# A change to a kernel

A Trainium2 kernel in raw Bass. Each change is traced through the code before it is run; then its result is given, and at the end why.

## The inputs

From the reference program:

~~~python
kernel_name = 'mk_gps_d1_gnn_r32_877eb1'
~~~

The reference program's inputs, by name, type and shape:

~~~text
x: float32 [625, 768]
src: int32 [10625]
dst: int32 [10625]
L0_gnn_W1s: float32 [768, 768]
L0_gnn_b1s: float32 [768]
L0_gnn_W1d: float32 [768, 768]
L0_gnn_b1d: float32 [768]
L0_gnn_attn1: float32 [8, 96]
L0_gnn_ln1_w: float32 [768]
L0_gnn_ln1_b: float32 [768]
L0_gnn_Wos: float32 [768, 768]
L0_gnn_bos: float32 [768]
L0_gnn_Wod: float32 [768, 768]
L0_gnn_bod: float32 [768]
L0_gnn_attno: float32 [1, 768]
L0_gnn_lno_w: float32 [768]
L0_gnn_lno_b: float32 [768]
L0_mix_qkv_w: float32 [2304, 768]
L0_mix_qkv_b: float32 [2304]
L0_mix_proj_w: float32 [768, 768]
L0_mix_proj_b: float32 [768]
L0_mix_proj_mat: float32 [256, 64]
L0_ffn_gate_weight: float32 [8, 768]
L0_ffn_gate_bias: float32 [8]
L0_ffn_w1: float32 [8, 512, 768]
L0_ffn_w2: float32 [8, 768, 512]
L0_ffn_w3: float32 [8, 512, 768]
L0_ffn_sw1: float32 [512, 768]
L0_ffn_sw2: float32 [768, 512]
L0_ffn_sw3: float32 [512, 768]
~~~

## The kernel

This version passes the check below. Parts that the changes do not touch are left out, as marked.

~~~python
from contextlib import ExitStack
import concourse.bass as bass
from concourse import mybir
ACT = mybir.ActivationFunctionType
ALU = mybir.AluOpType
AX = mybir.AxisListType
F32 = mybir.dt.float32
F32R = mybir.dt.float32r
F16 = mybir.dt.float16
I32 = mybir.dt.int32
N = 625
P = 125
T = N // P
D = 768
KC = D // 128
HALF = D // 2
# ... lines 17 to 28 left out
DX = D + HEADS1
MH = 12
MD = 64
# ... lines 32 to 38 stand in the diff
NB = (JOBS + 1) * BL
INTER = 512
IC = INTER // 128
# ... lines 42 to 44 left out
PIECE = 1536
def build(nc, x, src, dst, W1s, b1s, W1d, b1d, attn1, ln1_w, ln1_b, Wos, bos, Wod, bod, attno, lno_w,
          lno_b, qkv_wT, qk_bcols, v_brow, proj_wT, proj_b, proj_matT, gate_wT, gate_bias, moe_w, out):
    ctx = ExitStack()
    with ctx:
        def sem(name):
            return ctx.enter_context(nc.semaphore(name))
        def sb(name, shape, dt, stack=ctx):
            return stack.enter_context(nc.sbuf_tensor(name, shape, dt))
        def zone(tensors):
            with ExitStack() as here:
                return [sb(name, shape, dt, here) for name, shape, dt in tensors]
        def dram(name, shape, dt=F32):
            return nc.dram_tensor(name, shape, dt, kind="Internal").ap()
        WL = [DX, D + 1]
# ... lines 60 to 63 left out
        xf_rows = dram("xf_rows", (N, D))
        y_rows = dram("y_rows", (2 * N + 128, D))
        ident = sb("ident", [128, 128], F32)
        iota_i = sb("iota_i", [128, TP], I32)
# ... lines 68 to 87 left out
        qk_bias = sb("qk_bias", [128, 2 * KC], F32)
# ... lines 89 to 95 left out
        gate_w_raw = sb("gate_w_raw", [128, KC, 8], F32)
        gate_w_hi = sb("gate_w_hi", [128, KC, 8], F32R)
        gate_w_lo = sb("gate_w_lo", [128, KC, 8], F32R)
        ones_row = sb("ones_row", [1, P], F32)
        token_i = sb("token_i", [P, T, 2, 2], I32)
        token_f = sb("token_f", [P, T, 2, 2], F32)
        empty_i = sb("empty_i", [128, 1], I32)
# ... lines 103 to 109 left out
        numbers = sb("numbers", [P, 128], F32)
        job_count = sb("job_count", [P, 8], F32)
        job_end = sb("job_end", [P, 9], F32)
        job_cmp = sb("job_cmp", [P, JOBS + 1, 8], F32)
        job_expert_f = sb("job_expert_f", [P, JOBS + 1], F32)
        job_expert = sb("job_expert", [P, JOBS + 1], I32)
        jobs_i = sb("jobs_i", [P, 1], I32)
        blocks_f = sb("blocks_f", [P, T, 8], F32)
        list_block = sb("list_block", [P, T, 8], F32)
        before = sb("before", [P, T + 1, 8], F32)
        lower = sb("lower", [P, P], F32)
        ones = sb("ones", [P, P], F32)
        lst = sb("lst", [128, NB, 4], I32)
        gather_i = sb("gather_i", [128, BL], I32)
# ... lines 124 to 133 stand in the diff
        xt = sb("xt", [128, T * D], F32)
        xt_v = xt[:, 0:KC * N].rearrange("p (k n) -> p k n", k=KC)
        x2 = xt[0:P, :].rearrange("p (t d) -> p t d", t=T)
        (at,) = zone([("at", [128, 2, KC, TP], F32R)])
        mix_qt, mix_kt, mix_v, mix_kp, mix_kv = zone([
            ("mix_qt", [128, 2, N], F32), ("mix_kt", [128, 2, N], F32), ("mix_v", [P, 2, T, 2, MD + 1], F32),
# ... lines 140 to 147 stand in the diff
            ("wraw0", [128, KC, HALF], F32), ("wraw1", [128, KC, HALF], F32), ("fd_stage", [P, T, DX], F32)])
        ring_s, ring_d, hot_s, hot_d = zone([
            ("ring_s", [EP, G, DX], F32), ("ring_d", [EP, G, DX], F32),
            ("hot_s", [EP, G, TP], F16), ("hot_d", [EP, G, TP], F16)])
        _, mix_w, pmt, v_row, mix_out, mix_qp = zone([
            ("under_ring", [P, 2 * G * DX], F32), ("mix_w", [128, 2, KC, 3 * 128], F32),
            ("pmt", [128, MF], F32), ("v_row", [1, D], F32), ("mix_out", [P, T, MH, MD + 1], F32),
            ("mix_qp", [128, 2, 2, N], F32)])
        _, wraw9, wp8, wp9 = zone([
            ("under_ring2", [P, 2 * G * DX], F32), ("wraw9", [128, KC, HALF], F32),
            ("wp8", [128, 2, KC, HALF], F32R), ("wp9", [128, 2, KC, HALF], F32R)])
        wp, wraw = [wp0, wp1] * 4 + [wp8, wp9], [wraw0, wraw1] * 4 + [wraw8, wraw9]
        _, neg, elu_o_t, elu_m_t = zone([
            ("under_neg", [P, 6 * KC * HALF + T * DX], F32), ("neg", [128, NEG_W], F32),
            ("elu_o", [P, D], F32), ("elu_m", [P, D], F32)])
        dl2, dpt2, elu_o2, elu_m2 = zone([
            ("dl2", [P, T, N], F32), ("dpt2", [P, 4 * N], F32), ("elu_o2", [P, D], F32), ("elu_m2", [P, D], F32)])
        _, gnn, _, xf = zone([
            ("under_gnn", [P, 2 * G * DX], F32), ("gnn", [P, T, D], F32),
            ("under_xf", [P, 6 * 6 * INTER - 2 * G * DX - 2 * T * D], F32), ("xf", [P, T, D], F32)])
        (we,) = zone([("we", [128, 6, 6 * INTER], F32R)])
        _, eraw, silu = zone([("under_we", [128, 6 * 6 * INTER], F32), ("eraw", [128, 3, PIECE], F32),
                              ("silu", [128, 2, TP], F32)])
        (y_in,) = zone([("y_in", [P, T, 2, D], F32)])
        raws = [eraw[:, 0, :], eraw[:, 1, :], eraw[:, 2, :], raw3[:, :], raw4[:, :], raw5[:, :]]
        sb("zone_c", [128, 6 * 6 * INTER + 3 * PIECE + 2 * TP - T * D], F32)
        b1 = sb("b1", [P, T, D], F32)
        ps = ctx.enter_context(nc.psum_tensor("ps", [128, 8, 512], F32))
# ... lines 176 to 188 left out
        pool_turn = sem("pool_turn")
# ... lines 190 to 218 left out
        eraw_loaded = [sem(f"eraw_loaded{i}") for i in range(6)]
        dispatch_const, xf_stored = sem("dispatch_const"), sem("xf_stored")
        routed_ready, place_full, place_read = sem("routed_ready"), sem("place_full"), sem("place_read")
# ... lines 222 to 232 stand in the diff
        out_stored = sem("out_stored")
        step = sem("step")
        astep = sem("astep")
        def pt_psum(u):
            return ps[0:P, 2 * (u % 2):2 * (u % 2) + 2, :].rearrange("p a b -> p (a b)")[:, 512 - 4 * P:512 + P]
        def tr_psum(n, t):
            if n == 0:
                b = 2 * ((t + 2) % 4)
            elif n == 1:
                b = 6
            else:
                b = (0 if n == 3 else 4) + 2 * (t % 2)
            return (ps[:, b:b + 2, :].rearrange("p a b -> p (a b)")[:, 512 - 4 * P:512 + 2 * P]
# ... lines 246 to 267 stand in the diff
            return n * T + t + 1 if n < 2 else 2 * T + 2 * t + (n - 2) + 1
        block = ctx.enter_context(nc.Block())
        TABLE = 16 * len(PARTS) * T
# ... lines 271 to 281 left out
        def row(v):
            return v.rearrange("(a d) -> a d", a=1).to_broadcast([128, D])
        @block.sync
        def _(sp):
# ... lines 286 to 290 left out
            def load_half(q):
# ... lines 292 to 294 left out
                sp.dma_start(wraw[q][:, :, :], w.rearrange("(k p) n -> p k n", p=128)
                             [:, :, h * HALF:(h + 1) * HALF]).then_inc(raw_loaded[q % 2], 16)
# ... lines 297 to 369 left out
            sp.wait_ge(mix_full, mix_count("v", KC - 1, 0))
# ... lines 371 to 376 left out
            def load_piece(e, q, slot):
                sp.dma_start(raws[slot], moe_w[bass.ds(e, 1) if not isinstance(e, int) else slice(e, e + 1), q, :, :]
                             .rearrange("a p n -> (a p) n")).then_inc(eraw_loaded[slot], 16)
            def store_xf():
                for t in range(T):
                    sp.wait_ge(ln_done, 2 * T + t + 1)
                    for a, b in PARTS:
                        sp.dma_start(xf_rows[t * P + a:t * P + b, :], xf[a:b, t, :]).then_inc(xf_stored, 16)
            sp.wait_ge(xagain_used, 1)
            for q in range(6):
                if q == 3:
                    sp.wait_ge(agg_full[1], T)
# ... lines 389 to 417 stand in the diff
                                 .rearrange("(p j) d -> p j d", j=2)[a:b, :, :]).then_inc(y_loaded[t], 16)
            for t in range(T):
# ... lines 420 to 423 left out
        @block.gpsimd
        def _(pool):
            pool.memset(ident[:, :], 0.0).then_inc(const_ready, 1)
            pool.wait_ge(const_ready, 1)
            pool.affine_select(out=ident[:, :], in_=ident[:, :], compare_op=ALU.not_equal, fill=1.0, base=0,
# ... lines 429 to 442 left out
            def edges(l):
                def gather_src(t):
                    j = t % G
                    pool.indirect_dma_start(
                        out=ring_s[:, j, 0:WL[l]], out_offset=None, in_=table_src[l],
                        in_offset=bass.IndirectOffsetOnAxis(ap=src_i[:, t:t + 1], axis=0)).then_inc(gathered[j], 16)
                def gather_dst(t):
                    j = t % G
                    pool.indirect_dma_start(
                        out=ring_d[:, j, 0:WL[l]], out_offset=None, in_=table_dst[l],
                        in_offset=bass.IndirectOffsetOnAxis(ap=dst_i[:, t:t + 1], axis=0)).then_inc(gathered[j], 16)
                def scatter(t):
                    pool.indirect_dma_start(
                        out=dense_logits[l], out_offset=bass.IndirectOffsetOnAxis(ap=cell_i[:, t:t + 1], axis=0),
                        in_=logits[:, t, 0:HL[l]], in_offset=None).then_inc(scattered[t % W], 16)
# ... lines 458 to 472 left out
                        pool.wait_ge(scattered[t % W], scatters(l, t - W))
                    scatter(t)
# ... lines 475 to 508 stand in the diff
            def after(ins):
                ticks[0] += 1
# ... lines 511 to 515 left out
            def transposed_hi(n, t):
                cols = slice(t * P, (t + 1) * P)
                act.wait_ge(tr_full, n * T + t + 1)
                if n == 0:
                    act.copy(xt_v[:, :, cols], tr_psum(n, t))
                act.copy(at[:, 0, :, cols], tr_psum(n, t)).then_inc(tr_hi, 1)
            def weights_hi(qs):
                for q in qs:
# ... lines 524 to 526 left out
                    act.copy(wp[q][:, 0, :, :], wraw[q][:, :, :]).then_inc(w_hi, 1)
# ... lines 528 to 555 left out
            def dense(l):
# ... lines 557 to 576 left out
                for u in range(H * T + OUT_LAG[l] + (2 if l == 0 else 0)):
# ... lines 578 to 580 left out
                    if 0 <= v < H * T:
# ... lines 582 to 585 left out
                        act.copy(pt[:, m * N:(m + 1) * N], pt_psum(v)).then_inc(pt_copied[l], 1)
# ... lines 587 to 612 left out
            for n, (kind, r, h, i) in enumerate(MIX_STEPS):
# ... lines 614 to 618 left out
                if kind in ("q", "k"):
                    which, dstt = (0, mix_qt) if kind == "q" else (1, mix_kt)
                    c0, c1 = MIX_COLS[i]
                    last = act.activation(dstt[:, m, c0:c1], ps[:, b, 0:c1 - c0], ACT.Identity,
                                          bias=qk_bias[:, which * KC + r:which * KC + r + 1])
                elif kind == "v":
                    t0, t1 = (0, 4) if i == 0 else (4, T)
                    last = act.copy(mix_v[:, m, t0:t1, :, 0:MD],
                                    ps[0:P, b, 0:(t1 - t0) * 128].rearrange("p (t h d) -> p t h d", h=2, d=MD))
                elif kind == "kp":
                    t0, t1 = 2 * i, min(2 * i + 2, T)
                    last = features(mix_kp[:, h, t0:t1, :], ps[0:P, b, 0:(t1 - t0) * MF].rearrange("p (t m) -> p t m", m=MF))
                elif kind == "qp":
                    c0, c1 = MIX_COLS[i % 2]
                    last = features(mix_qp[:, h, i // 2, c0:c1], ps[:, b, 0:c1 - c0])
                elif kind == "kv":
                    last = act.copy(mix_kv[:, h, :, :], ps[:, b, 0:2 * (MD + 1)].rearrange("p (m d) -> p m d", m=2))
                else:
                    last = act.copy(mix_out[:, :, 2 * r + h, :], ps[0:P, b, 0:T * (MD + 1)].rearrange("p (t d) -> p t d", t=T))
# ... lines 638 to 643 left out
            act.copy(gate_w_hi[:, :, :], gate_w_raw[:, :, :]).then_inc(gw_hi, 1)
            def split_hi(g, qs):
                for q in qs:
                    if g is None:
                        act.wait_ge(eraw_loaded[q % 4], 16 * (q // 4 + 1))
                    else:
# ... lines 650 to 656 stand in the diff
            transposed_hi(3, 4)
            split_hi(None, (2, 3))
# ... lines 659 to 662 left out
            split_hi(None, (4, 5))
            for j in range(IC):
                a = 4 * (j % 2)
                act.wait_ge(up_full, j + 1)
                if j >= 2:
                    act.wait_ge(hid_lo, j - 1)
                act.activation(silu[:, j % 2, 0:314], ps[:, a, 0:314], ACT.Silu)
# ... lines 670 to 698 stand in the diff
            def after(ins):
                ticks[0] += 1
                ins.then_inc(step, 1)
                dve.wait_ge(step, ticks[0])
            def ln_stats(t, src):
                for h in range(2):
                    last = dve.bn_stats(stats[:, t, h, :], src[:, h * HALF:(h + 1) * HALF])
# ... lines 706 to 710 left out
            def normalise(t, src, dst):
                return dve.tensor_scalar(dst, src, mv[:, t, 0:1], rstd[:, t:t + 1], ALU.subtract, ALU.mult)
            def normalise_rows(t, v):
                after(dve.scalar_tensor_tensor(out=v, in0=v, scalar=mv[:, t, 0:1], in1=rows[0:P, 0, :],
                                               op0=ALU.subtract, op1=ALU.mult))
                return dve.scalar_tensor_tensor(out=v, in0=v, scalar=rstd[:, t:t + 1], in1=rows[0:P, 1, :],
                                                op0=ALU.mult, op1=ALU.add)
            def transposed_lo(n, t):
                cols = slice(t * P, (t + 1) * P)
                dve.wait_ge(tr_hi, n * T + t + 1)
                dve.tensor_tensor(at[:, 1, :, cols], tr_psum(n, t), at[:, 0, :, cols].bitcast(F32), ALU.subtract).then_inc(tr_lo, 1)
            def weights_lo(qs):
                for q in qs:
                    dve.wait_ge(w_hi, q + 1)
                    dve.tensor_tensor(wp[q][:, 1, :, :], wraw[q][:, :, :], wp[q][:, 0, :, :].bitcast(F32),
                                      ALU.subtract).then_inc(w_lo, 1)
            def products_out(q, dest, bias_row, name, attention=False, tiles=range(T)):
                h = q % 2
                dve.wait_ge(rows_loaded[name], 48 if name == "gat1" else 16)
                for t in tiles:
                    u = 5 * q + t
                    dve.wait_ge(mm_full, u + 1)
                    dve.tensor_tensor(dest[:, t, h * HALF:(h + 1) * HALF], ps[0:P, u % 4, 0:HALF],
                                      rows[0:P, bias_row, h * HALF:(h + 1) * HALF], ALU.add).then_inc(mm_used, 1)
# ... lines 735 to 773 left out
            dve.scalar_tensor_tensor(out=cell_i[:, :], in0=dst_f[:, :], scalar=float(N), in1=src_f[:, :],
                                     op0=ALU.mult, op1=ALU.add).then_inc(idx_ready, 1)
# ... lines 776 to 784 left out
            def scale_attention(l):
                dve.wait_ge(ext_ready, (2 * l + 2) * T)
                dve.tensor_scalar(rows[:, 2, :], rows[:, 2, :], 0.8, None, ALU.mult).then_inc(att_scaled, 1)
            def edge_sum(l, t):
                j = t % G
                dve.wait_ge(gathered[j], gathers(l, t))
                dve.tensor_tensor(ring_s[:, j, 0:WL[l]], ring_s[:, j, 0:WL[l]], ring_d[:, j, 0:WL[l]], ALU.add).then_inc(z_ready[l], 1)
            def edges_first():
# ... lines 793 to 796 left out
                def weigh(t):
                    dve.wait_ge(z_ready[0], t + 1)
                    v = ring_s[:, t % G, 0:D]
                    dve.scalar_tensor_tensor(out=v, in0=v, scalar=0.0, in1=rows[:, 2, :], op0=ALU.max, op1=ALU.mult).then_inc(mul_ready[0], 1)
                def heads(t):
                    dve.wait_ge(mul_ready[0], t + 1)
                    dve.tensor_reduce(head_sum[:, t % 2, :], ring_s[:, t % G, 0:D].rearrange("p (h d) -> p h d", h=HEADS1),
                                      AX.X, ALU.add).then_inc(sum_ready, 1)
                def total(t):
                    dve.wait_ge(sum_ready, t + 1)
                    dve.tensor_tensor(logits[:, t, :], head_sum[:, t % 2, :], ring_s[:, t % G, D:DX], ALU.add).then_inc(edge_done[0], 1)
# ... lines 808 to 819 left out
            def edges_second():
                def weigh(t):
                    dve.wait_ge(z_ready[1], t + 1)
                    j = t % G
                    dve.scalar_tensor_tensor(out=ring_d[:, j, 0:D], in0=ring_s[:, j, 0:D], scalar=0.0, in1=rows[:, 2, :],
                                             op0=ALU.max, op1=ALU.mult, accum_out=head_sum[:, t % 2, 0:1]).then_inc(mul_ready[1], 1)
                def total(t):
                    dve.wait_ge(mul_ready[1], t + 1)
                    dve.tensor_tensor(logits[:, t, 0:1], head_sum[:, t % 2, 0:1], ring_s[:, t % G, D:D + 1], ALU.add).then_inc(edge_done[1], 1)
# ... lines 829 to 836 left out
            def project():
                def divide():
# ... lines 839 to 841 left out
                    for t in range(T):
                        dve.tensor_tensor(b1[:, t, :].rearrange("p (h d) -> p h d", d=MD), mix_out[:, t, :, 0:MD],
                                          mix_rden[:, t, :].unsqueeze(2).to_broadcast([P, MH, MD]), ALU.mult).then_inc(mixo_done, 1)
# ... lines 845 to 852 left out
            def dense(l, dest):
# ... lines 854 to 861 left out
                def negate(c, h0=0, h1=H):
                    dve.tensor_scalar(mxv[:, c, h0:h1], mxv[:, c, h0:h1], -1.0, None, ALU.mult).then_inc(max_ready[l], 1)
# ... lines 864 to 946 left out
            def finish(c):
                o = gnn[:, c, :]
                ln_stats(c, o)
                ln_rstd(2, c)
                after(normalise_rows(c, o))
                after(dve.tensor_tensor(x2[:, c, :], x2[:, c, :], o, ALU.add))
                if c >= 2:
                    transposed_lo(3, c - 2)
                ln_stats(c, x2[:, c, :])
                ln_rstd(3, c)
                normalise(c, x2[:, c, :], xf[:, c, :]).then_inc(ln_done, 1)
# ... lines 958 to 973 left out
            dve.wait_ge(gw_hi, 1)
            dve.tensor_tensor(gate_w_lo[:, :, :], gate_w_raw[:, :, :], gate_w_hi[:, :, :].bitcast(F32), ALU.subtract).then_inc(gw_lo, 1)
# ... lines 976 to 987 stand in the diff
            split_lo(None, (2, 3))
            def cmp(o, a, b, op):
                after(dve.tensor_tensor(o, a, b, op))
            dve.wait_ge(gate_exp, 1)
            after(dve.tensor_scalar(gate_s[:, :, :], gate_s[:, :, :], 1.0, None, ALU.add))
            after(dve.reciprocal(gate_s[:, :, :], gate_s[:, :, :]))
            after(dve.tensor_tensor(gate_k[:, :, :], gate_s[:, :, :], gate_b[:, :].unsqueeze(1).to_broadcast([P, T, 8]), ALU.add))
            pairs = gate_k[:, :, :].rearrange("p t (g e) -> p t g e", e=2)
            after(dve.tensor_tensor(gate_g[:, :, :], pairs[:, :, :, 0], pairs[:, :, :, 1], ALU.add))
            def ranks(score, n):
                after(dve.memset(gate_r[:, :, 0:n], 0.0))
                for i in range(n):
# ... lines 1000 to 1005 left out
                    after(dve.tensor_tensor(gate_r[:, :, 0:n], gate_r[:, :, 0:n], gate_t[:, :, 0:n], ALU.add))
            ranks(gate_g, 4)
            after(dve.tensor_scalar(gate_t[:, :, 0:4], gate_r[:, :, 0:4], 2.0, -BIG, ALU.is_ge, ALU.mult))
            gt2 = gate_t[:, :, 0:4].unsqueeze(3).to_broadcast([P, T, 4, 2])
            after(dve.tensor_tensor(pairs, pairs, gt2, ALU.add))
            ranks(gate_k, 8)
            after(dve.tensor_scalar(gate_t[:, :, :], gate_r[:, :, :], 2.0, None, ALU.is_lt))
            after(dve.tensor_tensor(gate_s[:, :, :], gate_s[:, :, :], gate_t[:, :, :], ALU.mult))
            after(dve.tensor_reduce(gate_g[:, :, 0:1].rearrange("p t a -> p (t a)"), gate_s[:, :, :], AX.X, ALU.add))
            after(dve.tensor_scalar(gate_g[:, :, 0:1], gate_g[:, :, 0:1], 1e-6, None, ALU.add))
            after(dve.reciprocal(gate_g[:, :, 0:1], gate_g[:, :, 0:1]))
            after(dve.tensor_tensor(cw[:, :, 0:8], gate_s[:, :, :], gate_g[:, :, 0:1].to_broadcast([P, T, 8]), ALU.mult))
            dve.tensor_scalar(routed[:, :, :], gate_r[:, :, :], 2.0, None, ALU.is_lt).then_inc(routed_ready, 1)
            def entry(j, values, o):
                after(dve.tensor_scalar(step_f[:, :, :], gate_r[:, :, :], float(j), None, ALU.is_equal))
                after(dve.tensor_tensor(step_f[:, :, :], step_f[:, :, :], values, ALU.mult))
                after(dve.tensor_reduce(o, step_f[:, :, :], AX.X, ALU.add))
# ... lines 1023 to 1025 left out
            def places():
# ... lines 1027 to 1030 left out
                for t in range(T):
                    after(dve.tensor_tensor(before[:, t + 1, :], before[:, t, :], step_f[:, t, :], ALU.add))
                after(dve.tensor_scalar(job_count[:, :], before[:, T, :], 0.0, None, ALU.is_gt))
                for m in range(CAP, N, CAP):
                    after(dve.scalar_tensor_tensor(out=job_count[:, :], in0=before[:, T, :], scalar=float(m),
                                                   in1=job_count[:, :], op0=ALU.is_gt, op1=ALU.add))
                after(dve.memset(job_end[:, 0:1], 0.0))
                for e in range(ROUTED):
                    after(dve.tensor_tensor(job_end[:, e + 1:e + 2], job_end[:, e:e + 1], job_count[:, e:e + 1], ALU.add))
                after(dve.tensor_tensor(job_cmp[:, :, :], numbers[:, 0:JOBS + 1].unsqueeze(2).to_broadcast([P, JOBS + 1, 8]),
                                        job_end[:, 1:9].unsqueeze(1).to_broadcast([P, JOBS + 1, 8]), ALU.is_ge))
                after(dve.tensor_reduce(job_expert_f[:, :], job_cmp[:, :, :], AX.X, ALU.add))
                dve.tensor_copy(job_expert[:, :], job_expert_f[:, :])
                dve.tensor_copy(jobs_i[:, :], job_end[:, 8:9]).then_inc(jobs_ready, 1)
                after(dve.tensor_tensor(place[:, :, :], place[:, :, :], before[:, 0:T, :], ALU.add))
                after(dve.tensor_scalar(list_block[:, :, :], job_end[:, 0:8].unsqueeze(1).to_broadcast([P, T, 8]), float(BL), None, ALU.mult))
                after(dve.tensor_scalar(blocks_f[:, :, :], place[:, :, :], 128.0, None, ALU.is_ge))
                for m in range(256, N, 128):
                    after(dve.scalar_tensor_tensor(out=blocks_f[:, :, :], in0=place[:, :, :], scalar=float(m),
                                                   in1=blocks_f[:, :, :], op0=ALU.is_ge, op1=ALU.add))
                dve.scalar_tensor_tensor(out=place[:, :, :], in0=blocks_f[:, :, :], scalar=-128.0, in1=place[:, :, :],
                                         op0=ALU.mult, op1=ALU.add)
                after(dve.tensor_tensor(list_block[:, :, :], list_block[:, :, :], blocks_f[:, :, :], ALU.add))
# ... lines 1054 to 1060 left out
                for c in range(3):
                    v = (of_choice(2, NB) if c == 2 else
                         token_f[:, :, :, c].rearrange("p t j -> p (t j)").unsqueeze(2).to_broadcast([P, 2 * T, NB]))
                    last = dve.tensor_tensor(entries[:, :, :, c], block_hot[:, :, :], v, ALU.mult)
                last.then_inc(entries_ready, 1)
            def read_list():
                dve.wait_ge(list_full, 1)
                v = ps[:, 3, 400:400 + 3 * NB].rearrange("p (b c) -> p b c", c=3)
                dve.tensor_copy(lst[:, :, 0], v[:, :, 0])
                dve.tensor_copy(lst[:, :, 2].bitcast(F32), v[:, :, 2])
                after(dve.tensor_scalar(empty_row[:, :], v[:, :, 1], 0.0, empty_f[:, 0:1], ALU.is_equal, ALU.mult))
                dve.scalar_tensor_tensor(out=lst[:, :, 1], in0=v[:, :, 1], scalar=-1.0, in1=empty_row[:, :],
                                         op0=ALU.add, op1=ALU.add).then_inc(list_ready, 1)
            dve.wait_ge(xf_stored, 16 * len(PARTS) * T)
            split_lo(None, (4, 5))
            for j in range(IC):
                a = 4 * (j % 2) + 2
                dve.wait_ge(silu_done, j + 1)
                dve.tensor_tensor(silu[:, j % 2, 0:314], silu[:, j % 2, 0:314], ps[:, a, 0:314], ALU.mult)
                dve.tensor_tensor(silu[:, j % 2, 314:TP], silu[:, j % 2, 314:TP], ps[:, a + 1, 0:312], ALU.mult).then_inc(hid_f, 1)
                dve.wait_ge(hid_hi, j + 1)
                dve.tensor_tensor(hid[:, 1, j, :], silu[:, j % 2, :], hid[:, 0, j, :].bitcast(F32),
                                  ALU.subtract).then_inc(hid_lo, 1)
# ... lines 1084 to 1087 left out
            for u in range(10):
                if u in (0, 4):
                    split_lo(0, (0, 1) if u == 0 else (2, 3))
                t, h = u // 2, u % 2
# ... lines 1092 to 1125 stand in the diff
                    dve.tensor_tensor(x2[:, t, :], x2[:, t, :], y_in[:, t, j, :], ALU.add).then_inc(sum_done, 1)
                    if j == 0:
                        dve.wait_ge(sum_done, 2 * t + 1)
        @block.tensor
        def _(pe):
            def mm3(o, lt, r, start, stop):
                pe.matmul(o, lt(0), r(0), start=start, stop=False)
                pe.matmul(o, lt(0), r(1), start=False, stop=False)
                return pe.matmul(o, lt(1), r(0), start=False, stop=stop)
            def transposes(n, t, src):
# ... lines 1136 to 1142 left out
                elif n == 1:
                    pe.wait_ge(elu_min[0], 4)
                elif n == 3:
                    pe.wait_ge(pt_copied[1], T)
                for k in range(KC):
                    last = pe.transpose(tr_psum(n, t)[:, k, :], src[:, t, k * 128:(k + 1) * 128], ident[0:P, 0:P])
# ... lines 1149 to 1176 left out
            def count(j, start):
# ... lines 1178 to 1284 left out
            def gate_product(t):
                pe.wait_ge(tr_lo, 3 * T + t + 1)
                for k in range(KC):
                    last = mm3(ps[0:P, 7, t * 8:(t + 1) * 8], lambda s: at[:, s, k, t * P:(t + 1) * P],
                               lambda s: (gate_w_hi, gate_w_lo)[s][:, k, :], k == 0, k == KC - 1)
# ... lines 1290 to 1294 left out
                gate_product(t)
            transposes(3, 4, xf)
            gate_product(3)
# ... lines 1298 to 1304 stand in the diff
                if j >= 2:
                    pe.wait_ge(hid_f, j - 1)
                for m in range(2):
                    for n, (a, b_) in enumerate(((0, 314), (314, TP))):
# ... lines 1309 to 1311 left out
                        for k in range(KC):
                            last = mm3(ps[:, bank, 0:b_ - a], lambda s: w13[m][s][:, k, j * 128:(j + 1) * 128],
                                       lambda s: at[:, s, k, a:b_], k == 0, k == KC - 1)
                last.then_inc(up_full, 1)
                if j == 1:
                    pe.wait_ge(hid_f, 1)
                    pe.wait_ge(dispatch_const, 2)
                    pe.wait_ge(routed_ready, 1)
# ... lines 1320 to 1326 stand in the diff
                last = pe.matmul(ps[:, 3, 400:400 + 3 * NB], slot_hot[:, n, :], entries[:, n, :, :].rearrange("p b c -> p (b c)"),
                                 start=n == 0, stop=n == 2 * T - 1)
            last.then_inc(list_full, 1)
            for us in (range(4), range(4, 8), range(8, 10)):
                for k in range(IC):
                    if us[0] == 0:
                        pe.wait_ge(hid_lo, k + 1)
                    for u in us:
# ... lines 1335 to 1337 left out
                        if u >= 8 and k == 0:
                            pe.wait_ge(down_used, down_bank(u) + 1)
                        last = mm3(ps[0:P, down_bank(u), 0:HALF], lambda s: hid[:, s, k, t * P:(t + 1) * P],
                                   lambda s: w2v[s][:, k, h * HALF:(h + 1) * HALF], k == 0, k == IC - 1)
# ... lines 1342 to 1383 stand in the diff
    def features(r, h):
        return [("kp", r, h, i) for i in range(3)] + [("qp", r, h, i) for i in range(4)]
    steps = feed("q", 0) + feed("k", 0) + feed("v", 0)
    for r in range(KC):
# ... lines 1388 to 1401 left out
_ORDER = ['x', 'src', 'dst', 'W1s', 'b1s', 'W1d', 'b1d', 'attn1', 'ln1_w', 'ln1_b', 'Wos', 'bos', 'Wod', 'bod',
          'attno', 'lno_w', 'lno_b', 'qkv_wT', 'qk_bcols', 'v_brow', 'proj_wT', 'proj_b', 'proj_matT', 'gate_wT',
          'gate_bias', 'moe_w']
def lay_out(inputs):
# ... lines 1406 to 1410 left out
    g['x'], g['src'], g['dst'] = a['x'], a['src'], a['dst']
# ... lines 1412 to 1443 left out
~~~

## The check

Each version is built for the chip and then run in the instruction-level simulator with its race detector on. The run must end, and the outputs must be finite and agree with the reference within bounds. A version can fail by a data race, a semaphore race, a deadlock, NaN or inf, wrong values, a read of memory that it has not written, or a refusal by the build. The simulator fills memory that was never written with NaN and refuses most reads of bytes that still belong to an earlier tile.

## Change 1, to the kernel above

~~~diff
--- before.py
+++ after.py
@@ -32,7 +32,7 @@
 MF = 256
 EXPERTS = 9
 ROUTED = EXPERTS - 1
-CAP = 256
+CAP = 128
 BL = CAP // 128
 JOBS_MIN = -(-2 * N // CAP) // 2 * 2
 JOBS = -(-((2 * N + ROUTED * (CAP - 1)) // CAP) // 2) * 2
@@ -124,10 +124,10 @@
         scatter_i = sb("scatter_i", [128, BL], I32)
         counts, rows = zone([("counts", [P, T, N], F32), ("rows", [128, 4, D], F32)])
         (hid,) = zone([("hid", [128, 2, IC, TP], F32R)])
-        hid_s, raw4, raw5, y_1 = zone([("hid_s", [128, 2, IC, CAP], F32R), ("raw4", [128, PIECE], F32),
-                                       ("raw5", [128, PIECE], F32), ("y_1", [128, D], F32)])
+        hid_t, hid_rows, raw4, raw5, y_sb = zone([("hid_t", [128, 2, IC, CAP], F32R), ("hid_rows", [128, INTER], F32),
+                                                   ("raw4", [128, PIECE], F32), ("raw5", [128, PIECE], F32), ("y_sb", [128, D], F32)])
         sb("zone_d", [128, T * N + 4 * D], F32)
-        raw3, xg = zone([("raw3", [128, PIECE], F32), ("xg", [128, BL, D], F32)])
+        raw3, xg = zone([("raw3", [128, PIECE], F32), ("xg", [128, D], F32)])
         _, slot_hot, entries = zone([("under_hot", [128, PIECE], F32), ("slot_hot", [P, 2 * T, 128], F32), ("entries", [P, 2 * T, NB, 3], F32)])
         fs = sb("fs", [P, T, DX], F32)
         (wraw8,) = zone([("wraw8", [128, KC, HALF], F32)])
@@ -140,8 +140,7 @@
             ("mix_kp", [P, 2, T, MF], F32), ("mix_kv", [128, 2, 2, MD + 1], F32)])
         dl1 = zone([("dl_a", [P, N * 8], F32), ("dl_b", [P, N * 8], F32), ("de_a", [P, 8, N], F32),
                     ("de_b", [P, 8, N], F32), ("under_raw", [P, 2 * KC * TP - 5000 + 1], F32), ("dpt", [P, 4 * N], F32)])
-        atg0, atg1, y_0 = zone([("atg0", [128, 2, KC, CAP], F32R), ("atg1", [128, 2, KC, CAP], F32R), ("y_0", [128, D], F32)])
-        atg, y_sb = [atg0, atg1], [y_0, y_1]
+        (atg,) = zone([("atg", [128, 2, KC, CAP], F32R)])
         sb("zone_a", [128, 2 * KC * TP], F32)
         wp0, wp1, wraw0, wraw1, fd_stage = zone([
             ("wp0", [128, 2, KC, HALF], F32R), ("wp1", [128, 2, KC, HALF], F32R),
@@ -222,11 +221,11 @@
         jobs_ready, entries_ready, list_full, list_ready = (sem(n) for n in ("jobs_ready", "entries_ready", "list_full", "list_ready"))
         landed = sem("landed")
         gather_i_ready, scatter_i_ready = sem("gather_i_ready"), sem("scatter_i_ready")
-        xg_loaded = [sem(f"xg_loaded{i}") for i in range(BL)]
+        xg_loaded, ht_full = sem("xg_loaded"), sem("ht_full")
         tg_full, tg_hi, tg_lo, w1_used = sem("tg_full"), sem("tg_hi"), sem("tg_lo"), sem("w1_used")
         y_loaded = [sem(f"y_loaded{t}") for t in range(T)]
         sum_done = sem("sum_done")
-        e_hi, e_lo = sem("e_hi"), sem("e_lo")
+        up_hi, up_lo, w2_hi, w2_lo = (sem(n) for n in ("up_hi", "up_lo", "w2_hi", "w2_lo"))
         up_full, silu_done, hid_f, hid_hi, hid_lo = (sem(n) for n in
             ("up_full", "silu_done", "hid_f", "hid_hi", "hid_lo"))
         down_full, down_used = sem("down_full"), sem("down_used")
@@ -246,22 +245,24 @@
                     .rearrange("p (k n) -> p k n", k=KC))
         def first(g):
             return isinstance(g, int) and g == 0
-        def jobs(eng, start, body):
+        def jobs(eng, start, body, finish):
             start()
             for g in range(2):
-                body(g, g)
+                body(g)
             with eng.Fori(1, JOBS_MIN // 2) as m:
                 for parity in range(2):
-                    body(2 * m + parity, parity)
+                    body(2 * m + parity)
             eng.wait_ge(jobs_ready, 1)
             count = eng.value_load(jobs_i[0:1, 0:1], min_val=JOBS_MIN, max_val=JOBS)
             with eng.Fori(JOBS_MIN // 2, JOBS // 2) as m:
                 for parity in range(2):
                     with eng.If(count > 2 * m + parity):
-                        body(2 * m + parity, parity)
-        def tg_psum(b):
-            return (ps[:, 4 + 2 * b:6 + 2 * b, :].rearrange("p a b -> p (a b)")[:, 1024 - D:1024]
+                        body(2 * m + parity)
+            finish(count+1)
+        def tg_psum():
+            return (ps[:, 2:4, :].rearrange("p a b -> p (a b)")[:, 1024 - D:1024]
                     .rearrange("p (k n) -> p k n", k=KC))
+        HT_BANK, DOWN_BANKS = 4, (5, 6)
         def down_bank(u):
             return u if u < 8 else u - 6
         def ln_count(n, t):
@@ -389,29 +390,36 @@
                 if q == 4:
                     store_xf()
                 if q >= 4:
-                    sp.wait_ge(e_lo, q - 3)
+                    sp.wait_ge(up_lo, q - 3)
                 load_piece(ROUTED, q, q % 4)
             def load_pieces(g, qs):
                 at_job = slice(g, g + 1) if isinstance(g, int) else bass.ds(g, 1)
                 e = sp.value_load(job_expert[0:1, at_job], min_val=0, max_val=ROUTED)
                 for q in qs:
-                    if not isinstance(g, int):
-                        sp.wait_ge(e_lo, 6 * g + q + 1)
-                    elif q < 4:
-                        sp.wait_ge(e_lo, (5, 6, 3, 4)[q])
+                    if q >= 4:
+                        if not first(g):
+                            sp.wait_ge(w2_lo, 2 * g + q - 3)
+                    elif not first(g):
+                        sp.wait_ge(up_lo, 4 * g + q + 1)
+                    elif q < 2:
+                        sp.wait_ge(w2_lo, q + 1)
+                    else:
+                        sp.wait_ge(up_lo, q + 1)
                     load_piece(e, q, q)
+            def load_job(g):
+                load_pieces(g + 1, range(4))
+                load_pieces(g, (4, 5))
             sp.wait_ge(jobs_ready, 1)
             load_pieces(0, range(4))
             sp.wait_ge(down_full, 10)
-            load_pieces(0, (4, 5))
+            load_job(0)
             with sp.Fori(1, JOBS_MIN) as g:
-                load_pieces(g, range(6))
+                load_job(g)
             count = sp.value_load(jobs_i[0:1, 0:1], min_val=JOBS_MIN, max_val=JOBS)
             with sp.Fori(JOBS_MIN, JOBS) as g:
                 with sp.If(count > g):
-                    load_pieces(g, range(6))
-            load_pieces(count, range(4))
-            sp.wait_ge(landed, 16 * BL * count)
+                    load_job(g)
+            sp.wait_ge(landed, 16 * count)
             for t in range(T):
                 for a, b in PARTS:
                     sp.dma_start(y_in[a:b, t, :, :], y_rows[2 * P * t:2 * P * (t + 1), :]
@@ -475,34 +483,35 @@
             edges(0)
             edges(1)
             def gather_tokens(g):
-                blocks = slice(BL * g, BL * g + BL) if isinstance(g, int) else bass.ds(BL * g, BL)
-                pool.tensor_copy(gather_i[:, :], lst[:, blocks, 0]).then_inc(gather_i_ready, 1)
+                block = slice(g, g + 1) if isinstance(g, int) else bass.ds(g, 1)
+                pool.tensor_copy(gather_i[:, :], lst[:, block, 0]).then_inc(gather_i_ready, 1)
                 pool.wait_ge(gather_i_ready, g + 1)
-                for b in range(BL):
-                    pool.sem_inc(pool_turn, 1)
-                    pool.indirect_dma_start(
-                        out=xg[:, b, :], out_offset=None, in_=xf_rows,
-                        in_offset=bass.IndirectOffsetOnAxis(ap=gather_i[:, b:b + 1], axis=0)).then_inc(xg_loaded[b], 16)
+                pool.sem_inc(pool_turn, 1)
+                pool.indirect_dma_start(
+                    out=xg[:, :], out_offset=None, in_=xf_rows,
+                    in_offset=bass.IndirectOffsetOnAxis(ap=gather_i[:, 0:1], axis=0)).then_inc(xg_loaded, 16)
+            def scatter_rows(g):
+                if not first(g):
+                    pool.wait_ge(landed, 16 * g)
+                pool.tensor_copy(scatter_i[:, :], lst[:, bass.ds(g, 1), 1]).then_inc(scatter_i_ready, 1)
+                pool.wait_ge(scatter_i_ready, g + 1)
+                pool.wait_ge(down_used, 2 * g + 12)
+                pool.sem_inc(pool_turn, 1)
+                pool.indirect_dma_start(
+                    out=y_rows, out_offset=bass.IndirectOffsetOnAxis(ap=scatter_i[:, 0:1], axis=0),
+                    in_=y_sb[:, :], in_offset=None).then_inc(landed, 16)
             def start():
                 pool.wait_ge(list_ready, 1)
                 pool.wait_ge(xf_stored, 16 * len(PARTS) * T)
                 gather_tokens(0)
-            def body(g, parity):
-                pool.wait_ge(tg_full, BL * g + BL)
+            def body(g):
+                pool.wait_ge(tg_full, g + 1)
                 gather_tokens(g + 1)
                 if not first(g):
-                    pool.wait_ge(landed, 16 * BL * g)
-                pool.tensor_copy(scatter_i[:, :], lst[:, bass.ds(BL * g, BL), 1]).then_inc(scatter_i_ready, 1)
-                pool.wait_ge(scatter_i_ready, g + 1)
-                for b in range(BL):
-                    pool.wait_ge(down_used, 4 * g + 10 + 2 * b + 2)
-                    if b > 0:
-                        pool.wait_ge(landed, 16 * BL * g + 16 * b)
-                    pool.sem_inc(pool_turn, 1)
-                    pool.indirect_dma_start(
-                        out=y_rows, out_offset=bass.IndirectOffsetOnAxis(ap=scatter_i[:, b:b + 1], axis=0),
-                        in_=y_sb[b][:, :], in_offset=None).then_inc(landed, 16)
-            jobs(pool, start, body)
+                    scatter_rows(g - 1)
+            def finish(count):
+                scatter_rows(count - 1)
+            jobs(pool, start, body, finish)
         @block.scalar
         def _(act):
             ticks = [0]
@@ -650,7 +659,7 @@
                         act.wait_ge(eraw_loaded[q], 16 * g + 16 * (3, 3, 2, 2, 1, 1)[q])
                     src = raws[q % 4 if g is None else q]
                     m, h = q // 2, q % 2
-                    act.copy(we[:, 2 * m, h * PIECE:(h + 1) * PIECE], src).then_inc(e_hi, 1)
+                    act.copy(we[:, 2 * m, h * PIECE:(h + 1) * PIECE], src).then_inc(up_hi if q < 4 else w2_hi, 1)
             dense(1)
             split_hi(None, (0, 1))
             transposed_hi(3, 3)
@@ -670,29 +679,32 @@
                 act.activation(silu[:, j % 2, 314:TP], ps[:, a + 1, 0:312], ACT.Silu).then_inc(silu_done, 1)
                 act.wait_ge(hid_f, j + 1)
                 act.copy(hid[:, 0, j, :], silu[:, j % 2, :]).then_inc(hid_hi, 1)
-            def tokens_hi(g, parity):
-                for b in range(BL):
-                    act.wait_ge(tg_full, BL * g + b + 1)
-                    act.copy(atg[parity][:, 0, :, b * 128:(b + 1) * 128], tg_psum(b)).then_inc(tg_hi, 1)
+            def tokens_hi(g):
+                act.wait_ge(tg_full, g + 1)
+                act.copy(atg[:, 0, :, :], tg_psum()).then_inc(tg_hi, 1)
+            def hidden_hi(g):
+                act.wait_ge(ht_full, g + 1)
+                act.wait_ge(down_full, 2 * g + 10)
+                act.copy(hid_t[:, 0, :, :], ps[:, HT_BANK, :].rearrange("p (j n) -> p j n", j=IC)).then_inc(hid_hi, 1)
             def start():
                 act.wait_ge(up_full, IC)
                 split_hi(0, range(4))
-                tokens_hi(0, 0)
-            def body(g, parity):
-                act.wait_ge(down_full, 4 * g + 10)
-                split_hi(g, (4, 5))
+                tokens_hi(0)
+            def body(g):
+                if not first(g):
+                    hidden_hi(g - 1)
                 act.wait_ge(w1_used, g + 1)
                 split_hi(g + 1, (0, 1))
-                for j in range(IC):
-                    if j == IC - 2:
-                        tokens_hi(g + 1, 1 - parity)
-                    act.wait_ge(up_full, 4 * g + IC + j + 1)
-                    act.wait_ge(hid_lo, 4 * g + IC + j - 1)
-                    act.activation(silu[:, j % 2, 0:CAP], ps[:, j, 0:CAP], ACT.Silu).then_inc(silu_done, 1)
-                    act.wait_ge(hid_f, 4 * g + IC + j + 1)
-                    act.copy(hid_s[:, 0, j, :], silu[:, j % 2, 0:CAP]).then_inc(hid_hi, 1)
+                act.wait_ge(up_full, g + IC + 1)
+                act.wait_ge(hid_f, g + IC)
+                act.activation(silu[:, 0, 0:INTER], ps[:, 0, :], ACT.Silu).then_inc(silu_done, 1)
+                tokens_hi(g + 1)
                 split_hi(g + 1, (2, 3))
-            jobs(act, start, body)
+                act.wait_ge(down_full, 2 * g + 10)
+                split_hi(g, (4, 5))
+            def finish(count):
+                hidden_hi(count - 1)
+            jobs(act, start, body, finish)
         @block.vector
         def _(dve):
             ticks = [0]
@@ -976,12 +988,15 @@
             dense(1, gnn)
             def split_lo(g, qs):
                 for q in qs:
-                    dve.wait_ge(e_hi, q + 1 if g is None else 6 * g + 6 + q + 1)
+                    if q < 4:
+                        dve.wait_ge(up_hi, q + 1 if g is None else 4 * g + q + 5)
+                    else:
+                        dve.wait_ge(w2_hi, q - 3 if g is None else 2 * g + q - 1)
                     src = raws[q % 4 if g is None else q]
                     m, h = q // 2, q % 2
                     part = slice(h * PIECE, (h + 1) * PIECE)
                     dve.tensor_tensor(we[:, 2 * m + 1, part], src, we[:, 2 * m, part].bitcast(F32),
-                                      ALU.subtract).then_inc(e_lo, 1)
+                                      ALU.subtract).then_inc(up_lo if q < 4 else w2_lo, 1)
             split_lo(None, (0, 1))
             transposed_lo(3, 3)
             transposed_lo(3, 4)
@@ -1092,34 +1107,39 @@
                 dve.wait_ge(down_full, u + 1)
                 dve.tensor_tensor(x2[:, t, h * HALF:(h + 1) * HALF], x2[:, t, h * HALF:(h + 1) * HALF],
                                   ps[0:P, down_bank(u), 0:HALF], ALU.add).then_inc(down_used, 1)
-            def tokens_lo(g, parity):
-                for b in range(BL):
-                    cols = slice(b * 128, (b + 1) * 128)
-                    dve.wait_ge(tg_hi, BL * g + b + 1)
-                    dve.tensor_tensor(atg[parity][:, 1, :, cols], tg_psum(b), atg[parity][:, 0, :, cols].bitcast(F32),
-                                      ALU.subtract).then_inc(tg_lo, 1)
+            def tokens_lo(g):
+                dve.wait_ge(tg_hi, g + 1)
+                dve.tensor_tensor(atg[:, 1, :, :], tg_psum(), atg[:, 0, :, :].bitcast(F32), ALU.subtract).then_inc(tg_lo, 1)
+            def hidden_lo(g):
+                dve.wait_ge(hid_hi, g + IC + 1)
+                dve.tensor_tensor(hid_t[:, 1, :, :], ps[:, HT_BANK, :].rearrange("p (j n) -> p j n", j=IC),
+                                  hid_t[:, 0, :, :].bitcast(F32), ALU.subtract).then_inc(hid_lo, 1)
+            def weighted(g):
+                if not first(g):
+                    dve.wait_ge(landed, 16 * g)
+                w = lst[:, bass.ds(g, 1), 2].bitcast(F32)
+                for h in range(2):
+                    dve.wait_ge(down_full, 2 * g + h + 11)
+                    dve.tensor_scalar(y_sb[:, h * HALF:(h + 1) * HALF], ps[:, DOWN_BANKS[h], 0:HALF], w, None, ALU.mult).then_inc(down_used, 1)
             def start():
-                tokens_lo(0, 0)
-            def body(g, parity):
-                split_lo(g, (4, 5))
+                tokens_lo(0)
+            def body(g):
+                if not first(g):
+                    hidden_lo(g - 1)
                 split_lo(g + 1, (0, 1))
-                for j in range(IC):
-                    if j == IC - 2:
-                        tokens_lo(g + 1, 1 - parity)
-                    dve.wait_ge(silu_done, 4 * g + IC + j + 1)
-                    v = silu[:, j % 2, 0:CAP]
-                    dve.tensor_tensor(v, v, ps[:, j, CAP:2 * CAP], ALU.mult).then_inc(hid_f, 1)
-                    dve.wait_ge(hid_hi, 4 * g + IC + j + 1)
-                    dve.tensor_tensor(hid_s[:, 1, j, :], v, hid_s[:, 0, j, :].bitcast(F32), ALU.subtract).then_inc(hid_lo, 1)
+                dve.wait_ge(silu_done, g + IC + 1)
+                if not first(g):
+                    dve.wait_ge(ht_full, g)
+                dve.tensor_tensor(hid_rows[:, :], silu[:, 0, 0:INTER], ps[:, 1, :], ALU.mult).then_inc(hid_f, 1)
+                tokens_lo(g + 1)
                 split_lo(g + 1, (2, 3))
                 if not first(g):
-                    dve.wait_ge(landed, 16 * BL * g)
-                for u in range(4):
-                    b, h = u // 2, u % 2
-                    w = lst[:, bass.ds(BL * g + b, 1), 2].bitcast(F32)
-                    dve.wait_ge(down_full, 4 * g + 10 + u + 1)
-                    dve.tensor_scalar(y_sb[b][:, h * HALF:(h + 1) * HALF], ps[:, 4 + u, 0:HALF], w, None, ALU.mult).then_inc(down_used, 1)
-            jobs(dve, start, body)
+                    weighted(g - 1)
+                split_lo(g, (4, 5))
+            def finish(count):
+                hidden_lo(count - 1)
+                weighted(count - 1)
+            jobs(dve, start, body, finish)
             for t in range(T):
                 dve.wait_ge(y_loaded[t], 16 * len(PARTS))
                 for j in range(2):
@@ -1298,7 +1318,7 @@
             gate_product(4).then_inc(gate_full, 1)
             w13 = [[we[:, 2 * m + s, :].rearrange("p (k i) -> p k i", i=INTER) for s in range(2)] for m in range(2)]
             w2v = [we[:, 4 + s, :].rearrange("p (k d) -> p k d", d=D) for s in range(2)]
-            pe.wait_ge(e_lo, 4)
+            pe.wait_ge(up_lo, 4)
             for j in range(IC):
                 if j == 1:
                     pe.wait_ge(gate_exp, 1)
@@ -1320,7 +1340,7 @@
                     rt = routed[:, :, :].rearrange("p t e -> p (t e)")
                     pe.matmul(ps[0:P, 3, 320:360], lower[:, :], rt, start=True, stop=True)
                     pe.matmul(ps[0:P, 3, 360:400], ones[:, :], rt, start=True, stop=True).then_inc(place_full, 1)
-            pe.wait_ge(e_lo, 6)
+            pe.wait_ge(w2_lo, 2)
             pe.wait_ge(hid_f, IC - 1)
             pe.wait_ge(entries_ready, 1)
             for n in range(2 * T):
@@ -1342,42 +1362,49 @@
                         if k == IC - 1:
                             last.then_inc(down_full, 1)
             def transpose_tokens(g):
-                for b in range(BL):
-                    pe.wait_ge(xg_loaded[b], 16 * g + 16)
-                    for k in range(KC):
-                        last = pe.transpose(tg_psum(b)[:, k, :], xg[:, b, k * 128:(k + 1) * 128], ident[:, :])
-                    last.then_inc(tg_full, 1)
+                pe.wait_ge(xg_loaded, 16 * g + 16)
+                if not first(g):
+                    pe.wait_ge(tg_lo, g)
+                for k in range(KC):
+                    last = pe.transpose(tg_psum()[:, k, :], xg[:, k * 128:(k + 1) * 128], ident[:, :])
+                last.then_inc(tg_full, 1)
+            def up(m):
+                for k in range(KC):
+                    last = mm3(ps[:, m, :], lambda s: atg[:, s, k, :], lambda s: w13[m][s][:, k, :], k == 0, k == KC - 1)
+                return last
+            def transpose_hidden(g):
+                pe.wait_ge(hid_f, g + IC + 1)
+                for j in range(IC):
+                    last = pe.transpose(ps[:, HT_BANK, j * 128:(j + 1) * 128], hid_rows[:, j * 128:(j + 1) * 128], ident[:, :])
+                last.then_inc(ht_full, 1)
+            def down(g):
+                pe.wait_ge(w2_lo, 2 * g + 4)
+                pe.wait_ge(hid_lo, g + IC + 1)
+                pe.wait_ge(down_used, 2 * g + 10)
+                for h in range(2):
+                    for k in range(IC):
+                        last = mm3(ps[:, DOWN_BANKS[h], 0:HALF], lambda s: hid_t[:, s, k, :],
+                                   lambda s: w2v[s][:, k, h * HALF:(h + 1) * HALF], k == 0, k == IC - 1)
+                    last.then_inc(down_full, 1)
             def start():
                 pe.wait_ge(down_used, 10)
                 transpose_tokens(0)
-            def up(g, parity, m, j):
-                for k in range(KC):
-                    last = mm3(ps[:, j, m * CAP:(m + 1) * CAP], lambda s: w13[m][s][:, k, j * 128:(j + 1) * 128],
-                               lambda s: atg[parity][:, s, k, :], k == 0, k == KC - 1)
-                return last
-            def body(g, parity):
-                pe.wait_ge(e_lo, 6 * g + 6 + 2)
-                pe.wait_ge(tg_lo, BL * g + BL)
-                for j in range(IC):
-                    last = up(g, parity, 0, j)
-                last.then_inc(w1_used, 1)
-                pe.wait_ge(e_lo, 6 * g + 6 + 4)
-                for j in range(IC):
-                    if j == IC - 2:
-                        pe.wait_ge(down_used, 4 * g + 10)
-                        transpose_tokens(g + 1)
-                    up(g, parity, 1, j).then_inc(up_full, 1)
-                pe.wait_ge(e_lo, 6 * g + 6 + 6)
-                pe.wait_ge(tg_lo, BL * g + 2 * BL)
-                for k in range(IC):
-                    pe.wait_ge(hid_lo, 4 * g + IC + k + 1)
-                    for u in range(4):
-                        b, h = u // 2, u % 2
-                        last = mm3(ps[:, 4 + u, 0:HALF], lambda s: hid_s[:, s, k, b * 128:(b + 1) * 128],
-                                   lambda s: w2v[s][:, k, h * HALF:(h + 1) * HALF], k == 0, k == IC - 1)
-                        if k == IC - 1:
-                            last.then_inc(down_full, 1)
-            jobs(pe, start, body)
+            def body(g):
+                pe.wait_ge(up_lo, 4 * g + 6)
+                pe.wait_ge(tg_lo, g + 1)
+                pe.wait_ge(hid_f, g + IC)
+                up(0).then_inc(w1_used, 1)
+                if not first(g):
+                    transpose_hidden(g - 1)
+                pe.wait_ge(up_lo, 4 * g + 8)
+                up(1).then_inc(up_full, 1)
+                transpose_tokens(g + 1)
+                if not first(g):
+                    down(g - 1)
+            def finish(count):
+                transpose_hidden(count - 1)
+                down(count - 1)
+            jobs(pe, start, body, finish)
 def mixer_steps():
     def feed(kind, r):
         return [(kind, r, 0, i) for i in range(2)] if r < KC else []
~~~

### Trace

1. Hunks in order.
 - CAP 256→128, so BL=1. JOBS_MIN = 10, JOBS = 18 (2266//128 = 17, rounded up to even), NB = 19.
 - Zone under `zone_d`: `hid_t`, `hid_rows`, `raw4`, `raw5`, one `y_sb`. `xg` becomes [128, D]. One `atg`.
 - Semaphores: one `xg_loaded`, new `ht_full`; `e_hi/e_lo` split into `up_hi/up_lo` and `w2_hi/w2_lo`.
 - `jobs` gains `finish`, called as `finish(count+1)`; parity is gone. `tg_psum` moves to banks 2-3, HT_BANK is 4, DOWN_BANKS are 5 and 6.
 - sync: `load_job`, new wait counts. gpsimd: scatter one job late. scalar, vector, tensor: hidden transpose and down product one job late.

2. Space. The `hid_t` zone holds 1024+512+1536+1536+768 = 5376 floats, inside zone_d (625*5+3072 = 6197). `atg` takes 2*6*128 = 1536 floats, inside zone_a. `raw3`+`xg` is 2304 floats; the neighbouring zone is 1536+1280+10*19*3 = 3386, less than the former 1536+1280+780. PSUM list columns 400 to 457 fit bank 3. `before`, `job_cmp` and `numbers[:, 0:19]` fit their shapes. `silu[:, 0, 0:512]` fits TP, which is above 314. Closed.

3. Does the moved zone overwrite live `hid`? `raw4`/`raw5` lie where `hid` lies; SP loads them only after `sp.wait_ge(down_full, 10)`. `hid_rows` is written after `silu_done` 5, which follows `up_full` 5, behind the shared down products in the PE queue; matmuls complete in program order per the Trainium skill's TensorE page. `y_sb` is written after `down_full` 11. `hid_t` follows `ht_full` 1. Closed.

4. Weight counts. The shared expert leaves `up_lo` = 4, `w2_lo` = 2. Job g, piece q<4 brings `up_lo` to 4+4g+q+1. PE waits 4g+6 and 4g+8: pieces (0,1), then (0..3). For `up_hi`, `4 * g + q + 5` is the same sum; for `w2_hi`, `2 * g + q - 1` = 2+2g+(q-3). SP `load_pieces(1, range(4))` waits 5..8, the splits of job 0, done by DVE at u=0 and u=4 of the shared loop. For pieces 4,5 of job g, `2 * g + q - 3` is job g-1's split. Slot loads: slots 0,1 have two shared loads, 2,3 one, 4,5 none, matching (3,3,2,2,1,1). Closed.

5. Can the SP order stall? `load_job(g)` first needs splits of job g pieces 0..3 (DVE body g-1), then `w2_lo` of job g-1 (end of body g-1). Body g needs job g+1 pieces 0..3 and job g pieces 4,5, all issued by then. No cycle.

6. PSUM in the loop, g=1. PE waits `hid_f` 5 (shared 4 plus job 0), so banks 0 and 1 have been read. `transpose_hidden(0)` writes bank 4, free since `down_used` 10. `transpose_tokens(2)` waits `tg_lo` 2, so banks 2-3 were read by both ACT and DVE. `down(0)` waits `w2_lo` 4, `hid_lo` 5, `down_used` 10. At g=5: `transpose_hidden(4)` rewrites bank 4 after PE's own `down(3)` waited `hid_lo` 8, job 3's split. `down(4)` waits `down_used` 18, which is 10 plus jobs 0..3. ACT and DVE take bank 4 in turn through `hid_hi`. Closed.

7. SBUF reuse in the loop. ACT's `tokens_hi(g+1)` waits `tg_full` g+2, behind both `up` products in PE order, so `atg` is free. `hidden_hi(g-1)` waits `down_full` 2g+8, exactly `down(g-2)` complete. DVE `hid_rows` waits `ht_full` g. `weighted(g-1)` waits `landed` 16(g-1), scatters 0..g-2 complete. `split_hi(g, (4,5))` waits `down_full` 2g+10, so `down(g-1)` has read the old W2. Pool regathers `xg` after `tg_full` g+1; `scatter_rows(g-1)` waits `down_used` 2g+10, matching 10+2g. No race appears.

8. What index should `finish` get? Bodies run for g = 0..count-1: two static, a `Fori` to job 9, then those with `count > 2 * m + parity`. count is at least ceil(1250/128) = 10, so none before JOBS_MIN is surplus. Body g handles the hidden transpose and down of g-1, so after the last body the pending job is count-1. Each `finish(count)` uses `count - 1` of its parameter. The call is `finish(count+1)`, so the parameter minus one is the loaded count C, one job too far.

9. Run it with C = 10. PE: `transpose_hidden(10)` waits `hid_f` ≥ 10+4+1 = 15. DVE increments `hid_f` 4 times in the shared loop and once in each of bodies 0..9: 14 in all. DVE in `finish`: `hidden_lo(10)` waits `hid_hi` ≥ 15. ACT's `hid_hi` total is 4 shared plus `hidden_hi(0..8)`, nine more: 13. ACT in `finish`: `hidden_hi(10)` waits `ht_full` ≥ 11, while PE has made only transposes 0..8, so 9. PE waits on DVE, DVE on ACT, ACT on PE, and none can advance.

10. Could another queue free them? Pool: `scatter_rows(10)` waits `landed` ≥ 160; scatters 0..8 give 144, so Pool stops too. SP waits `landed` ≥ 16*10 = 160, also unmet. Nothing else increments `hid_f`, `ht_full` or `hid_hi` in the printed lines. For general C the gaps are the same: `hid_f` C+4 against C+5, `ht_full` C-1 against C+1, `landed` 16(C-1) against 16C.

11. Is there an earlier stop, such as an index outside `lst`? The shifted index C is at most 18 and NB is 19, so it stays in range. Gather of block C, list block 18 at most, also stays in range.

12. Weighing: steps 2 to 7 leave the steady loop ordered, with no earlier fault found. Step 9 is met on every schedule, as soon as the last body ends. The forecast is a hang: PE, ACT, DVE, Pool and SP all wait on counts that never arrive, before any output row is stored from the final sum.

Verdict before the run: it deadlocks (chance of passing: 2 in 100).

### Result

The version deadlocked.

~~~text
DeadlockException: Deadlock detected!
simulate(): machine quiescent with 14 timeline(s) still parked — deadlock:
  Core 0: PL waits for an instruction of its own.
  The program has branches, so an instruction said to be still to come may never run.
  Core 0: PL is stuck at I-12014 (FusedRegOps, just before kernel.py:496): landed (Sem222) is 208 and must be >= 224. PL I-2695 (DMACopy, kernel.py:500) would add 16, but comes 6 instructions after this wait, on the same engine.
  Core 0: PE is stuck at I-11908 (Matmult, kernel.py:1378): hid_f (Sem243) is 18 and must be >= 19. Everything found on this core that adds to it has run; DVE I-6917 (TensorTensor, kernel.py:1133) is the last in program order.
  Core 0: SP is stuck at I-556 (DMACopy, kernel.py:425): landed (Sem222) is 208 and must be >= 224. PL I-2695 (DMACopy, kernel.py:500) would add 16, but comes 6 instructions after I-12014, where PL is stuck.
  Core 0: ACT is stuck at I-12033 (FusedRegOps, just before kernel.py:688): ht_fu
~~~

## Trying a fix

Steps 8 and 9 found this fault. With count 14, PE's `hid_f` is 18 against 19, and PL's `landed` is 208 against 224, as step 10's gaps give. SP shares that 224; ACT's line is cut. `finish(count+1)` must pass `count`.

~~~diff
--- before.py
+++ after.py
@@ -259,5 +259,5 @@
                     with eng.If(count > 2 * m + parity):
                         body(2 * m + parity)
-            finish(count+1)
+            finish(count)
         def tg_psum():
             return (ps[:, 2:4, :].rearrange("p a b -> p (a b)")[:, 1024 - D:1024]
~~~

With `finish(count)`, every tail works on job count-1: `hid_f` needs C+4, `ht_full` C, and Pool's first `landed` wait 16(C-1), all reachable. The last scatter brings `landed` to 16C, which frees SP. The loop bodies had already run to their end. What remains is the tail and final sum, never yet executed: a race over `y_in` or wrong values could show. The splits of job C precede the last scatter, so that risk looks small. Chance of passing: 92 in 100.

The patched version ran through, but was refused by a rule of the check.

~~~text
negative_wait: it waits on a semaphore against a negative constant, or a register that may be negative, for which a chip waits for ever: leave such a wait out: ['DVE_tmp_6971', 'Pool_tmp_2674']
~~~

### A second try, on top of the first

The first try's cause was right: the version ran through. Another fault it hid now shows: `DVE_tmp_6971` and `Pool_tmp_2674` are wait registers that may be negative. Only DVE and Pool wait on `landed` for `16 * g` with a shifted index; in `finish` that is `16 * (count - 1)`, which the check likely cannot bound, though the run's value is at least 144. The change's one-job-late `weighted(g - 1)` and `scatter_rows(g - 1)` brought the subtraction in. The wait still has to protect `y_sb` and `scatter_i`. A repair can give the same guarantee with no subtraction: after job g-1 is weighted or scattered, the end of body g waits for `16 * g`. The last body, g = count-1, thereby supplies what `finish` needs. Both engines carry the slip, so both are mended.

~~~diff
--- before.py
+++ after.py
@@ -492,6 +492,4 @@
                     in_offset=bass.IndirectOffsetOnAxis(ap=gather_i[:, 0:1], axis=0)).then_inc(xg_loaded, 16)
             def scatter_rows(g):
-                if not first(g):
-                    pool.wait_ge(landed, 16 * g)
                 pool.tensor_copy(scatter_i[:, :], lst[:, bass.ds(g, 1), 1]).then_inc(scatter_i_ready, 1)
                 pool.wait_ge(scatter_i_ready, g + 1)
@@ -510,4 +508,5 @@
                 if not first(g):
                     scatter_rows(g - 1)
+                    pool.wait_ge(landed, 16 * g)
             def finish(count):
                 scatter_rows(count - 1)
@@ -1116,6 +1115,4 @@
                                   hid_t[:, 0, :, :].bitcast(F32), ALU.subtract).then_inc(hid_lo, 1)
             def weighted(g):
-                if not first(g):
-                    dve.wait_ge(landed, 16 * g)
                 w = lst[:, bass.ds(g, 1), 2].bitcast(F32)
                 for h in range(2):
@@ -1137,4 +1134,6 @@
                     weighted(g - 1)
                 split_lo(g, (4, 5))
+                if not first(g):
+                    dve.wait_ge(landed, 16 * g)
             def finish(count):
                 hidden_lo(count - 1)
~~~

Every `landed` wait now uses a job index without subtraction, and before weighting or scattering job g both engines have waited for `16 * g`. Scatter g-1 needs only `tg_full`, earlier landings and `down_used` from the same DVE body, so the earlier waits close no cycle. Scatter g follows DVE's wait through `down_used`, so no uncounted increment races. What remains is that the named registers may come from another expression; the list names just these two engines, which fits. Chance of passing: 88 in 100.

The patched version passed the check.

The run confirms that nothing refuses the version any more; it was not run on a chip. `finish(count)` cures the deadlock. The second patch over-orders: Pool now waits for scatter g-1 before it issues the next gather, giving up that overlap, and DVE waits a body earlier. Body and `finish` shifts went together, so neither is proven the flagged one. "Scatter g-1 needs only" omits `scatter_i_ready`, which Pool itself raises.

## Why change 1 failed

A wait above the total of all increments never passes; that follows from the code's own counting. A chip would hang too, since the Trainium skill's page on debugging hangs names unsatisfiable semaphore waits as a cause. Before the change `jobs` had no epilogue: body g did the down product and scatter of its own job, with its own index.

The second rule is the check's: a wait's register must not be one that may be negative. The late jobs shift the index down by one before the multiplication. The values reached were not negative, so that refusal concerned what could be shown of the register, not a stop in the run.

The trace in hindsight. Steps 8 to 10 decided it: the index handed to `finish` is one job too far, and the counts cannot be met. The worked case C = 10 has the same gaps as the run's larger count.

One reason is unsound. Step 2 says "fits TP, which is above 314", which does not show that 512 fits; the slices `314:TP` and `0:312` give TP = 626, so the conclusion holds.

Step 7 wrote the wait as 16(g-1) and checked its count, but not whether the shifted register could be bounded from below; the refusal after the first try came from such a register. The passing run of the patched version supports the ordering checks of steps 3 to 7 in the simulator only, and with the `landed` waits moved earlier.

To carry over. When a loop is software-pipelined so that each body completes the previous job, follow the epilogue's index through every wrapper and compare its wait counts with all the increments made up to the end of the last body, plus those that the epilogue itself can make before each wait. Check too that no wait count built from the shifted index may be negative.
